# A change to a kernel

A Trainium2 kernel in raw Bass. Each change is traced through the code before it is run; then its result is given, and at the end why.

## The inputs

The reference program's inputs, by name, type and shape:

~~~text
L0_attn_x: float32 [4, 512, 512]
L0_attn_Wq: float32 [512, 2048]
L0_attn_Wk: float32 [512, 2048]
L0_attn_Wv: float32 [512, 2048]
L0_attn_Wproj: float32 [2048, 512]
L0_attn_q_rms_w: float32 [128]
L0_attn_k_rms_w: float32 [128]
L0_attn_subln_w: float32 [128]
L0_ffn_w_router: float32 [512, 8]
L0_ffn_w_fc: float32 [8, 512, 512]
L0_ffn_w_proj: float32 [8, 512, 512]
~~~

## The kernel

This version passes the check below. Parts that the changes do not touch are left out, as marked.

~~~python
from contextlib import ExitStack
import numpy as np
import concourse.bass as bass
from concourse import mybir
dt = mybir.dt
F32, F32R = dt.float32, dt.float32r
ALU = mybir.AluOpType
ACT = mybir.ActivationFunctionType
AX = mybir.AxisListType
P = 128
B, T, C = 4, 512, 512
H, D = 16, 128
EPS = 1e-5
NT = B * T // P
TB = T // P
CT = C // P
HG = 4
NHG = H // HG
GW = HG * D
MASKED = 1e30
E = 8
F = 512
FT = F // P
SLOT_TILES = 2 * NT + E - 1
REGION_TILES = NT + 1
SPARE_TILE = E * REGION_TILES
WB = 24
RAW = 8
W_ROUNDS = NHG * CT
def proj_block(s):
    return (s % 3) * CT + s // 3 if s < 3 * CT else s
def expert_block(e):
    return (CT + FT) * ((e + 2) % 3)
def one(ap):
    return ap.rearrange("p o c -> p (o c)")
def rows_of(ap):
    return ap.rearrange("o p c -> (o p) c")
def attention_phase(nc, sem, x_t, w_all, qk_w, consts, y_scratch, ident, w_raw, w_hi, w_lo, y_first, subln_d, subln):
    ident_d, dist_d, slopes_d = consts
    y_of_tile = y_scratch[1:1 + NHG * NT, :, :].rearrange("(g t) p c -> t p g c", g=NHG)
    ctx = ExitStack()
    with ctx:
        def sb(name, shape, dtype=F32):
            return ctx.enter_context(nc.sbuf_tensor(name, shape, dtype))
        dist = sb("dist", [P, T])
        slopes = sb("slopes", [P, H])
        qkw = sb("qkw", [P, 2])
        q_scale = sb("q_scale", [P, 1])
        half = sb("half", [P, HG])
        eps = sb("eps", [P, HG])
        x_raw = sb("x_raw", [P, 2, CT * P])
        x_hi = sb("x_hi", [P, 2, CT * P], F32R)
        x_lo = sb("x_lo", [P, 2, CT * P], F32R)
        kt_hi = sb("kt_hi", [P, 2, HG, T], F32R)
        kt_lo = sb("kt_lo", [P, 2, HG, T], F32R)
        vs = sb("vs", [P, 2, TB, GW])
        qt_hi = sb("qt_hi", [P, HG, P], F32R)
        qt_lo = sb("qt_lo", [P, HG, P], F32R)
        ksq = sb("ksq", [P, GW])
        qsq = sb("qsq", [P, GW])
        ysq = sb("ysq", [P, GW])
        kn = sb("kn", [P, GW])
        qn = sb("qn", [P, GW])
        yn = sb("yn", [P, 2, GW])
        bias = sb("bias", [P, HG, T])
        logit = sb("logit", [P, T])
        prob = sb("prob", [P, T])
        prob_t = sb("prob_t", [P, T])
        small = sb("small", [P, 64])
        k_ms, q_ms, y_ms = small[:, 0:4], small[:, 4:8], small[:, 8:12]
        k_me, q_me, y_me = small[:, 12:16], small[:, 16:20], small[:, 20:24]
        k_r, q_r, y_r = small[:, 24:28], small[:, 28:32], small[:, 32:36]
        least = small[:, 36:40]
        row_sum = small[:, 40:48]
        sum_eps = small[:, 48:56]
        def ps(name):
            return ctx.enter_context(nc.psum_tensor(name, [P, GW], F32))
        k_ps, q_ps, v_ps = ps("k_ps"), ps("q_ps"), ps("v_ps")
        kt_ps, qt_ps = ps("kt_ps"), ps("qt_ps")
        score_ps, prob_ps, y_ps = ps("score_ps"), ps("prob_ps"), ps("y_ps")
        const_loaded = sem("const_loaded")
        x_loaded = [sem("x_loaded0"), sem("x_loaded1")]
        w_loaded, w_first = sem("w_loaded"), [sem(f"w_first{m}") for m in range(3)]
        w_rounded, w_ready = sem("w_rounded"), sem("w_ready")
        x_rounded, x_ready = sem("x_rounded"), sem("x_ready")
        k_projected, q_projected, v_projected = sem("k_projected"), sem("q_projected"), sem("v_projected")
        k_squared, q_squared, y_squared = sem("k_squared"), sem("q_squared"), sem("y_squared")
# ... lines 88 to 97 left out
        y_stored = [sem("y_stored0"), sem("y_stored1")]
        set_up, scale_set, biases_set = sem("set_up"), sem("scale_set"), sem("biases_set")
        block = ctx.enter_context(nc.Block())
        its = NHG * B
# ... lines 102 to 107 left out
        last_it = its - 1
        @block.sync
        def _(sp):
            for b in range(2):
                sp.nop(nofuse=True).then_inc(y_stored[b], 16)
            first = w_all[0:CT, :, :].rearrange("c p (m j) -> m p c j", m=3)
            for m, at in FIRST[0:2]:
                sp.dma_start(w_raw[:, at:at + CT, :], first[m]).then_inc(w_first[m], 16)
                if m == 1:
                    sp.dma_start(x_raw[:, 0, :], x_t[0]).then_inc(x_loaded[0], 16)
            sp.dma_start(ident[:, :], ident_d).then_inc(const_loaded, 16)
            sp.dma_start(qkw[:, :], qk_w).then_inc(const_loaded, 16)
            sp.dma_start(dist[:, :], dist_d).then_inc(const_loaded, 16)
            sp.dma_start(slopes[:, :], slopes_d).then_inc(const_loaded, 16)
            sp.dma_start(x_raw[:, 1, :], x_t[1]).then_inc(x_loaded[1], 16)
            sp.dma_start(subln[:, :], subln_d).then_inc(y_first, 16)
            sp.wait_ge(w_ready, CT)
            sp.dma_start(w_raw[:, 0:CT, :], first[2]).then_inc(w_first[2], 16)
            for n in (2, 3):
                sp.wait_ge(x_ready, n - 1)
                sp.dma_start(x_raw[:, n % 2, :], x_t[n]).then_inc(x_loaded[n % 2], 16)
            def body(it, last):
                sp.wait_ge(w_ready, it * 3 + 3 * (CT - 1) + 1)
                sp.dma_start(w_raw[:, bass.ds(raw_block(it, 0), 3), :].rearrange("p m j -> p (m j)"),
                             rows_of(w_all[bass.ds(it + CT, 1), :, :])).then_inc(w_loaded, 16)
                for i in range(TB):
                    if last and i == 1:
                        sp.wait_ge(w_ready, last_it * 3 + 3 * CT)
                        sp.wait_ge(y_stored[1], 16 * (((NHG - 1) * NT + 1) // 2 + 2))
                        sp.dma_start(w_raw[:, CT:2 * CT, :], y_of_tile[0]).then_inc(y_first, 16)
                    if not last:
                        sp.wait_ge(x_ready, it * TB + i + 3)
                        sp.dma_start(x_raw[:, i % 2, :], rows_of(x_t[bass.ds((it * TB + i + 4) % NT, 1), :, :]))\
                            .then_inc(x_loaded[i % 2], 16)
                    sp.wait_ge(y_normed, it * TB + i + 1)
                    sp.dma_start(rows_of(y_scratch[bass.ds(it * TB + i, 1), :, :]),
                                 yn[:, i % 2, :]).then_inc(y_stored[i % 2], 16)
            with sp.Fori(0, last_it) as it:
                body(it, False)
# ... lines 147 to 154 stand in the diff
                act.wait_ge(projected, count)
                nc.scalar.activation(out[:, :], src[:, :], ACT.Square, scale=float(D) ** -0.5).then_inc(done, 1)
            def round_x(parity, loaded):
                act.wait_ge(x_loaded[parity], loaded)
                nc.scalar.activation(x_hi[:, parity, :], x_raw[:, parity, :], ACT.Copy).then_inc(x_rounded, 1)
            def round_k(parity, i, count):
                act.wait_ge(k_turned, count)
                nc.scalar.activation(
                    kt_hi[:, bass.ds(parity, 1), :, i * P:(i + 1) * P].rearrange("p a h t -> p (a h) t"),
                    kt_ps[:, :].rearrange("p (h t) -> p h t", h=HG), ACT.Copy).then_inc(k_rounded, 1)
            def round_q(count):
                act.wait_ge(q_turned, count)
                nc.scalar.activation(qt_hi[:, :, :], qt_ps[:, :].rearrange("p (h t) -> p h t", h=HG),
                                     ACT.Copy, scale=q_scale[:, 0:1]).then_inc(q_rounded, 1)
            def keep_v(parity, i, count):
                act.wait_ge(v_projected, count)
                nc.scalar.activation(one(vs[:, bass.ds(parity, 1), i, :]), v_ps[:, :], ACT.Copy)\
                    .then_inc(v_ready, 1)
            for m, at in FIRST:
# ... lines 174 to 176 left out
                for c in range(CT):
                    if m == 2:
                        act.wait_ge(w_ready, 2 * CT)
                    nc.scalar.activation(w_hi[:, w_block(0, m, c), :], w_raw[:, at + c, :], ACT.Copy)\
# ... lines 181 to 191 left out
            def body(it, last):
                for i in range(TB):
                    n = it * TB + i
                    width = P * (i + 1)
                    nxt, nxt_i = (it % 2, i + 1) if i < TB - 1 else ((it + 1) % 2, 0)
                    ahead = not (last and i == TB - 1)
                    def softmax(h):
                        act.wait_ge(logits_ready, n * HG + h + 1)
                        nc.scalar.activation(prob[:, 0:width], logit[:, 0:width], ACT.Exp, scale=-1.0,
                                             bias=least[:, h:h + 1],
                                             accum_out=row_sum[:, (i % 2) * HG + h:(i % 2) * HG + h + 1])\
                            .then_inc(probs_ready, 1)
                    def keep_prob_t(h):
                        act.wait_ge(probs_turned, n * HG + h + 1)
# ... lines 206 to 217 left out
                    if i < 3:
                        act.wait_ge(w_loaded, it * 16 + 16)
                        nc.scalar.activation(
                            one(w_hi[:, bass.ds(w_block((it // CT + 1) % 2, i, it % CT), 1), :]),
                            one(w_raw[:, bass.ds(raw_block(it, i), 1), :]), ACT.Copy).then_inc(w_rounded, 1)
# ... lines 223 to 232 left out
                    half_ = slice((i % 2) * HG, (i % 2 + 1) * HG)
                    act.wait_ge(probs_ready, n * HG + HG)
# ... lines 235 to 240 left out
        def _(pool):
# ... lines 242 to 246 left out
            def rstd_y(parity, count):
                rstd(y_ms, y_me, y_r, y_summed, y_biased, y_rstd, count, sum_eps[:, parity * HG:(parity + 1) * HG])
# ... lines 249 to 251 left out
            def body(it, last):
                for i in range(TB):
                    rstd_y((i + 1) % 2, it * TB + i + 1)
                    if not (last and i == TB - 1):
                        rstd_kq(it * TB + i + 2)
# ... lines 257 to 261 left out
            rstd_y(1, its * TB + 1)
        @block.vector
        def _(dve):
            def heads(ap):
                return ap.rearrange("p (h d) -> p h d", h=HG)
# ... lines 267 to 269 left out
            def normalise(out, src, r, ready, count, done):
                dve.wait_ge(ready, count)
                nc.vector.tensor_tensor(heads(out), heads(src[:, :]),
                                        r.unsqueeze(2).to_broadcast([P, HG, D]), ALU.mult).then_inc(done, 1)
# ... lines 274 to 282 left out
            def split_k(parity, i, count):
# ... lines 284 to 286 left out
                nc.vector.tensor_tensor(lo, kt_ps[:, :].rearrange("p (h t) -> p h t", h=HG), hi, ALU.subtract)\
# ... lines 288 to 292 left out
            for s, (m, at) in enumerate(FIRST):
                if m == 1:
                    split_x(0, 1)
                for c in range(CT):
                    dve.wait_ge(w_rounded, s * CT + c + 1)
                    blk = w_block(0, m, c)
                    nc.vector.tensor_tensor(w_lo[:, blk, :], w_raw[:, at + c, :], w_hi[:, blk, :],
                                            ALU.subtract).then_inc(w_ready, 1)
            dve.wait_ge(const_loaded, 64)
# ... lines 302 to 313 left out
            def set_biases(hg):
                for h in range(HG):
                    nc.vector.tensor_scalar(bias[:, h, :], dist[:, :], slopes[:, bass.ds(hg * HG + h, 1)], None,
                                            ALU.mult).then_inc(biases_set, 1)
                dve.wait_ge(biases_set, hg * HG + HG)
                dve.nop(nofuse=True)
            def body(hg, b, last):
                it = hg * B + b
                for i in range(TB):
                    n = it * TB + i
                    width = P * (i + 1)
                    nxt, nxt_i = (it % 2, i + 1) if i < TB - 1 else ((it + 1) % 2, 0)
                    ahead = not (last and i == TB - 1)
                    def logits(h):
                        dve.wait_ge(scored, n * HG + h + 1)
# ... lines 329 to 335 left out
                    dve.wait_ge(y_stored[i % 2], it * 32 + 16 * (i // 2 + 1))
                    normalise(yn[:, i % 2, :], y_ps, y_r, y_rstd, n + 1, y_normed)
# ... lines 338 to 353 left out
                    if i < 3:
                        dve.wait_ge(w_rounded, it * 3 + 3 * CT + i + 1)
                        blk = w_block((hg + 1) % 2, i, b)
                        nc.vector.tensor_tensor(
                            one(w_lo[:, bass.ds(blk, 1), :]), one(w_raw[:, bass.ds(raw_block(it, i), 1), :]),
                            one(w_hi[:, bass.ds(blk, 1), :]), ALU.subtract).then_inc(w_ready, 1)
            with dve.Fori(0, NHG - 1) as hg:
# ... lines 361 to 363 left out
            set_biases(NHG - 1)
            with dve.Fori(0, B - 1) as b:
                body(NHG - 1, b, False)
            body(NHG - 1, B - 1, True)
            row_means(ysq, y_ms, y_squared, its * TB + 1, y_summed)
            dve.wait_ge(y_stored[0], 16 * (its * TB // 2 + 1))
            normalise(yn[:, 0, :], y_ps, y_r, y_rstd, its * TB + 1, y_normed)
        @block.tensor
        def _(pe):
            def project(out, m, x_buf, parity, first=0, last=3 * CT):
                for s in range(first, last):
                    c, part = divmod(s, 3)
                    xs = (x_hi, x_hi, x_lo)[part][:, x_buf, c * P:(c + 1) * P]
                    ws = one((w_hi, w_lo, w_hi)[part][:, bass.ds(w_block(parity, m, c), 1), :])
                    mm = nc.tensor.matmul(out[:, :], xs, ws, start=(s == 0), stop=(s == 3 * CT - 1))
                return mm
            def turn(out, src, done):
                for h in range(HG):
                    mm = nc.tensor.transpose(out[:, h * P:(h + 1) * P], src[:, h * D:(h + 1) * D], ident[:, :])
# ... lines 383 to 385 left out
            for s, ((m, _at), out, done) in enumerate(zip(FIRST, (k_ps, q_ps, v_ps),
# ... lines 387 to 391 left out
            pe.wait_ge(const_loaded, 64)
# ... lines 393 to 396 left out
            def body(it, last):
                for i in range(TB):
                    n = it * TB + i
                    now = it % 2
                    xb = (i + 1) % 2
                    wp = (it // B) % 2 if i < TB - 1 else ((it + 1) // B) % 2
                    width = P * (i + 1)
                    ahead = not (last and i == TB - 1)
                    def score(h):
                        for part in range(3):
                            qs = (qt_hi, qt_hi, qt_lo)[part][:, h, :]
                            ks = (kt_hi, kt_lo, kt_hi)[part]
                            keys = ks[:, bass.ds(now, 1), h, 0:width]
                            keys = keys.to_broadcast([P, 2, P]) if i == 0 else one(keys)
                            mm = nc.tensor.matmul(score_ps[:, 0:max(width, 2 * P)], qs, keys,
                                                  start=(part == 0), stop=(part == 2))
                        mm.then_inc(scored, 1)
                    def turn_probs(h):
                        pe.wait_ge(probs_ready, n * HG + h + 1)
                        for j in range(i + 1):
                            mm = nc.tensor.transpose(prob_ps[:, j * P:(j + 1) * P], prob[:, j * P:(j + 1) * P],
                                                     ident[:, :])
                        mm.then_inc(probs_turned, 1)
                    def attend(h):
                        pe.wait_ge(prob_t_ready, n * HG + h + 1)
# ... lines 422 to 430 left out
                    if ahead:
                        pe.wait_ge(x_ready, n + 2)
                        if i == TB - 1:
# ... lines 434 to 441 left out
                    attend(0)
                    turn_probs(1)
                    score(2)
                    if ahead:
                        pe.wait_ge(k_normed, n + 2)
                        turn(kt_ps, kn, k_turned)
                        project(v_ps, 2, xb, wp, 0, 4)
                    attend(1)
                    turn_probs(2)
                    score(3)
                    if ahead:
                        project(v_ps, 2, xb, wp, 4, 8)
                        pe.wait_ge(q_normed, n + 2)
                        turn(qt_ps, qn, q_turned)
                    attend(2)
                    turn_probs(3)
                    if ahead:
                        project(v_ps, 2, xb, wp, 8, 12).then_inc(v_projected, 1)
                    attend(3).then_inc(y_done, 1)
# ... lines 461 to 466 stand in the diff
    with engine.Fori(1, NT // 2 - 1) as half:
        for b in range(2):
            step(half * 2 + b, b, half)
    for s in (NT - 2, NT - 1):
# ... lines 471 to 477 stand in the diff
    ctx = ExitStack()
    with ctx:
        def sb(name, shape, dtype=F32):
            return ctx.enter_context(nc.sbuf_tensor(name, shape, dtype))
        w_r = sb("w_r", [P, CT, E])
        before = sb("before", [P, P])
        experts = sb("experts", [P, E])
        run = sb("run", [P, E])
        y_raw = sb("y_raw", [P, 2, NHG, GW])
        yt_hi = sb("yt_hi", [P, NHG, GW], F32R)
        yt_lo = sb("yt_lo", [P, NHG, GW], F32R)
        x_nat = sb("x_nat", [P, 2, C])
        res = sb("res", [P, C])
        stats = sb("stats", [P, 6])
        mean_var = sb("mean_var", [P, 2])
        var_eps = sb("var_eps", [P, 1])
        rstd = sb("rstd", [P, 1])
        half = sb("half2", [P, 1])
        eps = sb("eps2", [P, 1])
        x1_t = sb("x1_t", [P, C])
        ones = sb("ones", [P, P])
        floors = sb("floors", [P, E * NT])
        tiles = sb("tiles", [P, SLOT_TILES * E])
# ... lines 501 to 513 left out
        next_slot = sb("next_slot", [P, E])
        pick = sb("pick", [P, 2, E])
        slot_f = sb("slot_f", [P, 2])
        def ps(name):
            return ctx.enter_context(nc.psum_tensor(name, [P, C], F32))
        turn_ps = [ps(f"turn_ps{g}") for g in range(NHG)]
        out_ps = [ps("out_ps0"), ps("out_ps1")]
        x1_ps, router_ps = ps("x1_ps"), ps("router_ps")
        rank_ps, total_ps = router_ps[:, E:2 * E], router_ps[:, 2 * E:3 * E]
        const_loaded, table_step = sem("p_const_loaded"), sem("table_step")
        wp_loaded, wp_rounded, wp_ready = sem("wp_loaded"), sem("wp_rounded"), sem("wp_ready")
        y_loaded = [sem("y_loaded0"), sem("y_loaded1")]
        x_loaded = [sem("xn_loaded0"), sem("xn_loaded1")]
        set_up = sem("p_set_up")
        y_turned, yt_rounded, yt_ready = sem("y_turned"), sem("yt_rounded"), sem("yt_ready")
        projected, summed, stats_done = sem("projected"), sem("res_summed"), sem("stats_done")
        var_ready, var_biased, rstd_ready = sem("var_ready"), sem("var_biased"), sem("rstd_ready")
        x1_ready, x1_turned, x1_t_ready = sem("x1_ready"), sem("x1_turned"), sem("x1_t_ready")
        x1_kept = sem("x1_kept")
        routed, logits_kept, best_found = sem("routed"), sem("logits_kept"), sem("best_found")
        best_placed, chosen, taken_set = sem("best_placed"), sem("chosen"), sem("taken_set")
        both_ready, ranked, run_ready = sem("both_ready"), sem("ranked"), sem("run_ready")
        next_ready, picked, slot_summed = sem("next_ready"), sem("picked"), sem("slot_summed")
        slots_ready, we_loaded = sem("slots_ready"), sem("we0_loaded")
        block = ctx.enter_context(nc.Block())
        y_tiles = y_scratch[1:1 + NHG * NT, :, :].rearrange("(g t) p c -> t p g c", g=NHG)
        x_tiles = x_d.rearrange("(t p) c -> t p c", p=P)
        LAST = NHG - 1
        def tile_of(tiles, t):
            return tiles[t] if isinstance(t, int) else rows_of(tiles[bass.ds(t, 1), :, :])
        @block.sync
        def _(sp):
            def load_y(t, b):
                src = y_tiles[t] if isinstance(t, int) else \
                    y_tiles[bass.ds(t, 1), :, :, :].rearrange("o p g c -> (o p) g c")
                sp.dma_start(y_raw[:, b, :, :], src).then_inc(y_loaded[b], 16)
            def load_x(t, b):
                sp.dma_start(x_nat[:, b, :], tile_of(x_tiles, t)).then_inc(x_loaded[b], 16)
            sp.dma_start(w_raw[:, 0:CT, :], w_last).then_inc(wp_loaded, 16)
            load_y(1, 1)
# ... lines 554 to 562 stand in the diff
                    sp.nop(nofuse=True)
                    load_x(s + 1, 1 - b)
            token_steps(sp, step)
            sp.wait_ge(ends_known, 1)
            pad(sp, 0)
        @block.scalar
        def _(act):
            def round_y(g, count):
                act.wait_ge(y_turned, count)
                nc.scalar.activation(yt_hi[:, g, :], turn_ps[g][:, :], ACT.Copy, scale=subln[:, 0:1])\
                    .then_inc(yt_rounded, 1)
            def keep_x1(t, b):
                act.wait_ge(x1_turned, t + 1)
# ... lines 576 to 584 stand in the diff
            act.wait_ge(wp_loaded, 16)
            for h in range(HG):
                nc.scalar.activation(w_hi[:, proj_block(LAST * HG + h), :], w_raw[:, h, :], ACT.Copy)\
                    .then_inc(wp_rounded, 1)
            def step(s, b, h):
                for g in range(NHG):
                    if not (isinstance(s, int) and s == NT - 1):
                        round_y(g, s * NHG + NHG + g + 1)
                    if g == 1 and not before_step(s, 1):
                        keep_x1(s - 1, 1 - b)
            token_steps(act, step)
# ... lines 596 to 617 stand in the diff
                pool.wait_ge(var_biased, t + 1)
                nc.gpsimd.tensor_tensor(rstd[:, :], var_eps[:, :], half[:, :], ALU.pow).then_inc(rstd_ready, 1)
            def dispatch(t, b):
                pool.wait_ge(slots_ready, t + 1)
                pool.nop(nofuse=True)
                for j in range(2):
                    pool.indirect_dma_start(slots_x, bass.IndirectOffsetOnAxis(ap=slot_now[:, b, j:j + 1], axis=0),
                                            x1_now[:, b, :], None).then_inc(dispatched[b], 16)
# ... lines 626 to 631 stand in the diff
            token_steps(pool, step)
            inverse_std(NT - 1)
            dispatch(NT - 2, 0)
            dispatch(NT - 1, 1)
        @block.vector
        def _(dve):
            def split_y(g, count):
                dve.wait_ge(yt_rounded, count)
                nc.vector.scalar_tensor_tensor(yt_lo[:, g, :], turn_ps[g][:, :], subln[:, 0:1],
                                               yt_hi[:, g, :], ALU.mult, ALU.subtract).then_inc(yt_ready, 1)
            def add_residual(t, b, loaded):
                dve.wait_ge(projected, t + 1)
                dve.wait_ge(x_loaded[b], loaded)
                nc.vector.tensor_tensor(res[:, :], out_ps[b][:, :], x_nat[:, b, :], ALU.add).then_inc(summed, 1)
                dve.wait_ge(summed, t + 1)
                nc.vector.bn_stats(stats[:, :], res[:, :]).then_inc(stats_done, 1)
                dve.wait_ge(stats_done, t + 1)
                dve.nop(nofuse=True)
                nc.vector.bn_aggr(mean_var[:, :], stats[:, :]).then_inc(var_ready, 1)
            def layernorm(t, b, sent):
                dve.wait_ge(rstd_ready, t + 1)
                if sent is not None:
                    dve.wait_ge(x1_kept, t - 1)
                    dve.wait_ge(dispatched[b], sent)
                nc.vector.tensor_scalar(x1_now[:, b, :], res[:, :], mean_var[:, 0:1], rstd[:, 0:1],
                                        ALU.subtract, ALU.mult).then_inc(x1_ready, 1)
            def choose(t):
                dve.wait_ge(routed, t + 1)
                nc.vector.tensor_copy(logits[:, :], router_ps[:, 0:E]).then_inc(logits_kept, 1)
                dve.wait_ge(logits_kept, t + 1)
                dve.nop(nofuse=True)
                nc.vector.max(best[:, :], logits[:, :]).then_inc(best_found, 1)
                dve.wait_ge(best_found, t + 1)
                dve.nop(nofuse=True)
                nc.vector.max_index(best_at[:, :], best[:, :], logits[:, :]).then_inc(best_placed, 1)
                out = gap[:, t:t + 1] if isinstance(t, int) else gap[:, bass.ds(t, 1)]
                nc.vector.tensor_tensor(out, best[:, 1:2], best[:, 0:1], ALU.subtract)
                dve.wait_ge(best_placed, t + 1)
                nc.vector.tensor_copy(choice[:, :], best_at[:, 0:2]).then_inc(chosen, 1)
                dve.wait_ge(chosen, t + 1)
                nc.vector.tensor_tensor(taken[:, :, :], experts[:, :].unsqueeze(1).to_broadcast([P, 2, E]),
                                        choice[:, :].unsqueeze(2).to_broadcast([P, 2, E]), ALU.is_equal)\
                    .then_inc(taken_set, 1)
                dve.wait_ge(taken_set, t + 1)
                nc.vector.tensor_tensor(both[:, :], taken[:, 0, :], taken[:, 1, :], ALU.add).then_inc(both_ready, 1)
            def place(t, b):
                dve.wait_ge(ranked, t + 1)
                dve.wait_ge(run_ready, t + 1)
                nc.vector.tensor_tensor(next_slot[:, :], rank_ps, run[:, :], ALU.add).then_inc(next_ready, 1)
                nc.vector.tensor_tensor(run[:, :], total_ps, run[:, :], ALU.add).then_inc(run_ready, 1)
# ... lines 682 to 688 left out
                nc.vector.tensor_copy(slot_now[:, b, :], slot_f[:, :]).then_inc(slots_ready, 1)
                out = slot[:, t, :] if isinstance(t, int) else one(slot[:, bass.ds(t, 1), :])
                nc.vector.tensor_copy(out, slot_f[:, :])
            def slot_tables():
# ... lines 693 to 698 left out
                nc.vector.tensor_copy(run_i[:, :], run[:, :]).then_inc(ends_known, 1)
                then(nc.vector.tensor_tensor(over[:, :, :], run[:, :].unsqueeze(2).to_broadcast([P, E, NT]),
                                             floors[:, :].rearrange("p (e t) -> p e t", e=E), ALU.is_gt))
# ... lines 702 to 704 left out
                tile_numbers = tiles[:, :].rearrange("p (k e) -> p k e", e=E)
# ... lines 706 to 717 left out
                nc.vector.tensor_copy(bases[:, :], floors[:, :].rearrange("p (e t) -> p e t", e=E)[:, :, 0])
# ... lines 719 to 722 left out
            dve.wait_ge(y_first, 32)
            for g in range(NHG):
                split_y(g, g + 1)
            for h in range(HG):
                dve.wait_ge(wp_rounded, h + 1)
                blk = proj_block(LAST * HG + h)
                nc.vector.tensor_tensor(w_lo[:, blk, :], w_raw[:, h, :], w_hi[:, blk, :],
                                        ALU.subtract).then_inc(wp_ready, 1)
            dve.wait_ge(const_loaded, 96)
            dve.nop(nofuse=True).then_inc(run_ready, 1)
            def step(s, b, h):
                turning = not (isinstance(s, int) and s == NT - 1)
# ... lines 735 to 738 left out
                if turning:
                    split_y(0, s * NHG + NHG + 1)
                if not before_step(s, 1):
                    layernorm(s - 1, 1 - b, None if before_step(s, 3) else 32 * h - 32 + 32 * b)
                if turning:
                    split_y(1, s * NHG + NHG + 2)
                    split_y(2, s * NHG + NHG + 3)
                if not before_step(s, 1):
                    choose(s - 1)
                if turning:
                    split_y(3, s * NHG + NHG + 4)
# ... lines 750 to 757 left out
        def _(pe):
            def turn_y(src, g):
                for h in range(HG):
                    mm = nc.tensor.transpose(turn_ps[g][:, h * P:(h + 1) * P],
                                             src[:, h * P:(h + 1) * P], ident[:, :])
                mm.then_inc(y_turned, 1)
            def project(b, g):
                for h in range(HG):
                    for part in range(3):
                        ys = (yt_hi, yt_hi, yt_lo)[part][:, g, h * P:(h + 1) * P]
                        ws = (w_hi, w_lo, w_hi)[part][:, proj_block(g * HG + h), :]
                        mm = nc.tensor.matmul(out_ps[b][:, :], ys, ws, start=(g == h == part == 0),
                                              stop=(g == NHG - 1 and h == HG - 1 and part == 2))
                return mm
            def turn_x1(t, b):
                pe.wait_ge(x1_ready, t + 1)
                for c in range(CT):
                    mm = nc.tensor.transpose(x1_ps[:, c * P:(c + 1) * P], x1_now[:, b, c * P:(c + 1) * P], ident[:, :])
                mm.then_inc(x1_turned, 1)
            def route(t):
                pe.wait_ge(x1_t_ready, t + 1)
                for c in range(CT):
                    mm = nc.tensor.matmul(router_ps[:, 0:E], x1_t[:, c * P:(c + 1) * P], w_r[:, c, :],
                                          start=(c == 0), stop=(c == CT - 1))
                mm.then_inc(routed, 1)
            def rank(t):
                pe.wait_ge(both_ready, t + 1)
                nc.tensor.matmul(rank_ps, before[:, :], both[:, :], start=True, stop=True)
                nc.tensor.matmul(total_ps, ones[:, :], both[:, :], start=True, stop=True).then_inc(ranked, 1)
            pe.wait_ge(y_first, 32)
            for g in range(NHG):
                turn_y(w_raw[:, CT + g, :], g)
            def step(s, b, h):
                for g in range(NHG):
                    pe.wait_ge(yt_ready, s * NHG + g + 1)
                    if before_step(s, 1) and g == LAST:
                        pe.wait_ge(wp_ready, HG)
                    mm = project(b, g)
                    if g == NHG - 1:
                        mm.then_inc(projected, 1)
                    if not (isinstance(s, int) and s == NT - 1):
# ... lines 799 to 801 left out
                    if not before_step(s, 1):
                        if g == 1:
                            turn_x1(s - 1, 1 - b)
                        if g == 2:
                            if before_step(s, 2):
                                pe.wait_ge(const_loaded, 96)
# ... lines 808 to 815 left out
def expert_phase(nc, sem, w_experts, slots_x, slots_y, out_d, tables, shared):
    ident, w_raw, w_hi, w_lo, x1, x1_now, gap, slot, slot_now, we_split, dispatched = shared
    run_i, end_i, n_tiles, bases, owner, from_tile, zeros, ends_known, tables_known, pad = tables
    ctx = ExitStack()
    with ctx:
        def sb(name, shape, dtype=F32):
            return ctx.enter_context(nc.sbuf_tensor(name, shape, dtype))
# ... lines 823 to 828 left out
        xs = sb("xs", [P, 2, C])
        xt_hi = sb("xt_hi", [P, 2, C], F32R)
        xt_lo = sb("xt_lo", [P, 2, C], F32R)
# ... lines 832 to 835 left out
        yo = sb("yo", [P, 2, C])
        GB = RAW // 2
        acc = sb("acc", [P, C])
        res = sb("res3", [P, 2, C])
# ... lines 840 to 845 left out
        fin = sb("fin", [P, 2, C])
        def ps(name):
            return ctx.enter_context(nc.psum_tensor(name, [P, C], F32))
# ... lines 849 to 853 left out
        we_loaded = sem("we_loaded")
# ... lines 855 to 870 left out
        def slot_steps(engine, slot_step):
            with engine.Fori(0, LOOPED) as pair:
# ... lines 873 to 876 left out
        def more(k, ahead):
            return (k if isinstance(k, int) else 2 * LOOPED - 1) + ahead < SLOT_TILES
        @block.sync
        def _(sp):
            for b in range(2):
                sp.nop(nofuse=True).then_inc(yo_stored[b], 16)
            def load(k, b):
                at = sp.value_load(from_tile[0:1, k:k + 1] if isinstance(k, int) else from_tile[0:1, bass.ds(k, 1)],
# ... lines 885 to 900 left out
            def slot_step(k, b, h):
# ... lines 902 to 909 left out
                out = y_slots[k] if isinstance(k, int) else rows_of(y_slots[bass.ds(k, 1), :, :])
# ... lines 911 to 920 left out
        def _(pool):
            def load_and_split(e, end):
                blk = expert_block(e)
                src = w_experts[e] if isinstance(e, int) else rows_of(w_experts[bass.ds(e, 1), :, :])
                if end is not None:
                    pool.dma_start(w_raw[:, :, :].rearrange("p s f -> p (s f)"), src).then_inc(we_loaded, 16)
                    pool.wait_ge(down_done, end)
                    pool.nop(nofuse=True)
                hi = w_hi[:, blk:blk + WT, :] if isinstance(e, int) else w_hi[:, bass.ds(blk, WT), :]
                pool.dma_start(hi.rearrange("p s f -> p (s f)"), src).then_inc(we_loaded, 16)
                if end is None:
                    pool.dma_start(w_raw[:, :, :].rearrange("p s f -> p (s f)"), src).then_inc(we_loaded, 16)
                pool.wait_ge(we_loaded, 32 * e)
                for s in range(WT):
                    hi, lo = (w[:, blk + s, :] if isinstance(e, int) else one(w[:, bass.ds(blk + s, 1), :])
                              for w in (w_hi, w_lo))
                    nc.gpsimd.tensor_tensor(lo, w_raw[:, s, :], hi, ALU.subtract).then_inc(we_split, 1)
# ... lines 938 to 947 left out
            def gather(t):
                if t >= GB:
                    pool.wait_ge(summed, t - GB + 1)
                for j in range(2):
                    pool.indirect_dma_start(w_raw[:, t % GB * 2 + j, :], None, slots_y,
# ... lines 953 to 993 left out
        def _(dve):
# ... lines 995 to 1042 left out
            for t in range(NT):
                b = t % 2
                dve.wait_ge(gathered[t % GB], 32 * (t // GB + 1))
                nc.vector.scalar_tensor_tensor(acc[:, :], w_raw[:, t % GB * 2, :], gate[:, 0, t:t + 1],
                                               x1[:, t, :], ALU.mult, ALU.add).then_inc(acc_done, 1)
                dve.wait_ge(acc_done, t + 1)
                nc.vector.scalar_tensor_tensor(res[:, b, :], w_raw[:, t % GB * 2 + 1, :], gate[:, 1, t:t + 1],
# ... lines 1050 to 1058 left out
        def _(pe):
            def turn_x(b, loaded):
                pe.wait_ge(xs_loaded[b], loaded)
                for c in range(CT):
                    mm = nc.tensor.transpose(xt_ps[b][:, c * P:(c + 1) * P], xs[:, b, c * P:(c + 1) * P], ident[:, :])
                mm.then_inc(xs_turned, 1)
            def times(out, b, hi, lo, first_block):
                for c in range(CT):
                    for part in range(3):
                        a = (hi, hi, lo)[part][:, b, c * P:(c + 1) * P]
                        w = one((w_hi, w_lo, w_hi)[part][:, bass.ds(first_block + c, 1), :])
                        mm = nc.tensor.matmul(out[:, :], a, w, start=(c == part == 0), stop=(c == CT - 1 and part == 2))
                return mm
            def load_owner(k):
                at = owner[0:1, k:k + 1] if isinstance(k, int) else owner[0:1, bass.ds(k, 1)]
                return pe.value_load(at, min_val=0, max_val=E - 1)
            def up(b, e, count):
                pe.wait_ge(xt_ready, count)
                pe.wait_ge(we_split, WT * e + WT)
                times(h_ps[b], b, xt_hi, xt_lo, expert_block(e)).then_inc(up_done, 1)
# ... lines 1079 to 1082 left out
            def slot_step(k, b, h):
                pe.wait_ge(hid_ready, k + 2)
                for c in range(FT):
                    mm = nc.tensor.transpose(ht_ps[b][:, c * P:(c + 1) * P], hid[:, b, c * P:(c + 1) * P], ident[:, :])
                mm.then_inc(hid_turned, 1)
                if more(k, 1):
                    up(1 - b, load_owner(k + 1), k + 2)
                if more(k, 2):
                    turn_x(b, h * 16 + 32)
                e = load_owner(k)
                pe.wait_ge(ht_ready, k + 1)
                times(ye_ps[b], b, ht_hi, ht_lo, expert_block(e) + CT).then_inc(down_done, 1)
            slot_steps(pe, slot_step)
def build(nc, a, out_d):
    y_scratch = nc.dram_tensor("y_scratch", [NHG * NT + 1, P, GW], F32).ap()
    slots_x = nc.dram_tensor("slots_x", [(SPARE_TILE + 1) * P, C], F32).ap()
    slots_y = nc.dram_tensor("slots_y", [SLOT_TILES * P, C], F32).ap()
    ctx = ExitStack()
    with ctx:
        def sem(name):
            return ctx.enter_context(nc.semaphore(name))
        def sb(name, shape, dtype=F32):
            return ctx.enter_context(nc.sbuf_tensor(name, shape, dtype))
        w_raw = sb("w_raw", [P, RAW, GW])
        w_hi = sb("w_hi", [P, WB, GW], F32R)
        w_lo = sb("w_lo", [P, WB, GW], F32R)
# ... lines 1109 to 1116 stand in the diff
        def pad(engine, e):
            if e == E:
                at = SPARE_TILE * P
                rows = slots_x[at:at + P, :]
            else:
                at = engine.value_load(run_i[0:1, e:e + 1], min_val=0, max_val=(SPARE_TILE - 1) * P)
                rows = slots_x[bass.ds(at, P), :]
            engine.dma_start(rows, zeros[:, :]).then_inc(padded[e > 0], 16)
        pad.done = padded
        tables = (run_i,
                  sb("end_i", [P, E], dt.int32),
                  sb("n_tiles", [P, E]),
                  sb("bases", [P, E]),
                  sb("owner", [P, SLOT_TILES], dt.int32),
                  sb("from_tile", [P, SLOT_TILES], dt.int32),
                  zeros, sem("ends_known"), sem("tables_known"), pad)
        shared = (ident, w_raw, w_hi, w_lo,
                  sb("x1", [P, NT, C]), sb("x1_now", [P, 2, C]),
                  sb("gap", [P, NT]),
# ... lines 1136 to 1142 stand in the diff
def layout(inputs):
    x = np.ascontiguousarray(inputs["L0_attn_x"]).reshape(B * T, C)
    row, col = np.arange(P)[:, None], np.arange(T)[None, :]
    dist = (T - P + row - col).astype(np.float32)
    dist[dist < 0] = MASKED
    slopes = np.array([2.0 ** (-(i + 1) / 2) for i in range(H)], np.float32)
    def rows(v):
        return np.ascontiguousarray(np.broadcast_to(np.asarray(v, np.float32).reshape(1, -1), (P, np.size(v))))
    qkv = np.stack([np.asarray(inputs["L0_attn_W" + m]).reshape(CT, P, NHG, GW) for m in "qkv"])
    proj = np.asarray(inputs["L0_attn_Wproj"]).reshape(NHG * HG, P, C)
    w_all = np.concatenate([qkv.transpose(3, 1, 2, 0, 4).reshape(W_ROUNDS, P, 3 * GW),
                            proj[:3 * CT].reshape(CT, 3, P, C).transpose(0, 2, 1, 3).reshape(CT, P, 3 * C)])
    experts = np.concatenate([np.asarray(inputs["L0_ffn_w_fc"]).reshape(E, CT, P, F),
                              np.asarray(inputs["L0_ffn_w_proj"]).reshape(E, FT, P, C)], axis=1)
    bases = np.arange(E) * REGION_TILES * P
    floors = bases[:, None] + np.concatenate([[-1], P * np.arange(1, NT)])[None, :]
    return {
        "x_t": np.ascontiguousarray(x.reshape(NT, P, CT, P).transpose(0, 3, 2, 1)).reshape(NT, P, CT * P),
        "x": x,
        "w_all": np.ascontiguousarray(w_all),
        "w_last": np.ascontiguousarray(proj[3 * CT:].transpose(1, 0, 2)),
        "w_experts": np.ascontiguousarray(experts.transpose(0, 2, 1, 3)).reshape(E, P, (CT + FT) * F),
        "qk_w": np.ascontiguousarray(np.stack([inputs["L0_attn_q_rms_w"], inputs["L0_attn_k_rms_w"]], axis=1)),
        "subln_w": np.ascontiguousarray(inputs["L0_attn_subln_w"]).reshape(D, 1),
        "w_router": np.ascontiguousarray(inputs["L0_ffn_w_router"]),
        "ident": np.eye(P, dtype=np.float32), "dist": dist, "slopes": rows(slopes),
        "before": np.triu(np.ones((P, P), np.float32), 1),
        "experts": rows(np.arange(E)), "bases": rows(bases), "floors": rows(floors),
        "tiles": rows(np.repeat(np.arange(SLOT_TILES), E)),
    }
def kernel(**inputs):
# ... lines 1174 to 1178 left out
    out_d = nc.dram_tensor("out", [B * T, C], F32, kind="ExternalOutput").ap()
    build(nc, aps, out_d)
    result = run_bass_kernel_spmd(nc, [{f"in_{n}": v for n, v in arrays.items()}], core_ids=[0])
    return result.results[0]["out"].reshape(B, T, C)
~~~

## The check

Each version is built for the chip and then run in the instruction-level simulator with its race detector on. The run must end, and the outputs must be finite and agree with the reference within bounds. A version can fail by a data race, a semaphore race, a deadlock, NaN or inf, wrong values, a read of memory that it has not written, or a refusal by the build. The simulator fills memory that was never written with NaN and refuses most reads of bytes that still belong to an earlier tile. The race detector takes semaphore waits and drains, with what follows from them, as order. Queue order serves between TensorE's matmuls and transposes, except in the row-tile case below; on another engine it does not order a compute instruction's write after an earlier compute instruction's read, whatever the distance. It also counts as data races, when nothing orders them, two engines on one PSUM bank and 32-partition quadrant, reads included; two matmuls from different row tiles of one tiling mode into one bank and quadrant; and two Pool instructions in which different Q7 cores both read or both write the same 16 partitions, the cores being counted from each operand's start partition. A wait on an engine's compute instruction covers its earlier compute instructions. Most reads of SBUF or PSUM bytes last written under another tensor's name are refused, padding included.

## Change 1, to the kernel above

~~~diff
--- before.py
+++ after.py
@@ -147,8 +147,6 @@
             body(last_it, True)
             sp.wait_ge(y_normed, its * TB + 1)
             sp.dma_start(y_scratch[its * TB, :, :], yn[:, 0, :]).then_inc(y_stored[0], 16)
-            sp.wait_ge(y_stored[0], 16 * (its * TB // 2 + 2))
-            sp.wait_ge(y_stored[1], 16 * (its * TB // 2 + 1))
         @block.scalar
         def _(act):
             def square(out, src, projected, count, done):
@@ -461,6 +459,10 @@
             with pe.Fori(0, last_it) as it:
                 body(it, False)
             body(last_it, True)
+    def wait_for_y(engine):
+        engine.wait_ge(y_stored[0], 16 * (its * TB // 2 + 2))
+        engine.wait_ge(y_stored[1], 16 * (its * TB // 2 + 1))
+    return wait_for_y
 def token_steps(engine, step):
     for s in (0, 1):
         step(s, s, 0)
@@ -471,7 +473,7 @@
         step(s, s % 2, s // 2)
 def before_step(s, limit):
     return isinstance(s, int) and s < limit
-def residual_phase(nc, sem, y_scratch, w_last, subln, y_first, x_d, w_router, route_consts, w_experts,
+def residual_phase(nc, sem, y_scratch, w_last, subln, y_first, wait_for_y, x_d, w_router, route_consts, w_experts,
                    slots_x, tables, shared):
     ident, w_raw, w_hi, w_lo, x1, x1_now, gap, slot, slot_now, we_split, dispatched = shared
     run_i, end_i, n_tiles, bases, owner, from_tile, zeros, ends_known, tables_known, pad = tables
@@ -554,9 +556,14 @@
             load_x(0, 0)
             load_x(1, 1)
             load_y(2, 0)
+            sp.dma_start(w_r[:, :, :], w_router.rearrange("(c p) e -> p c e", p=P)).then_inc(const_loaded, 16)
+            for dst, src in zip((before, experts, run, floors, tiles), route_consts):
+                sp.dma_start(dst[:, :], src).then_inc(const_loaded, 16)
             def step(s, b, h):
                 if not before_step(s, 1) and not (isinstance(s, int) and s >= NT - 2):
                     sp.wait_ge(y_turned, s * NHG + NHG)
+                    if isinstance(s, int) and s == NT - 3:
+                        wait_for_y(sp)
                     load_y(s + 2, b)
                 if not before_step(s, 1) and not (isinstance(s, int) and s == NT - 1):
                     sp.wait_ge(summed, s)
@@ -576,9 +583,6 @@
                 nc.scalar.activation(x1_t[:, :], x1_ps[:, :], ACT.Copy).then_inc(x1_t_ready, 1)
                 out = x1[:, t, :] if isinstance(t, int) else one(x1[:, bass.ds(t, 1), :])
                 nc.scalar.activation(out, x1_now[:, b, :], ACT.Copy).then_inc(x1_kept, 1)
-            act.dma_start(w_r[:, :, :], w_router.rearrange("(c p) e -> p c e", p=P)).then_inc(const_loaded, 16)
-            for dst, src in zip((before, experts, run, floors, tiles), route_consts):
-                act.dma_start(dst[:, :], src).then_inc(const_loaded, 16)
             act.wait_ge(y_first, 32)
             for g in range(NHG):
                 round_y(g, g + 1)
@@ -596,22 +600,22 @@
             keep_x1(NT - 1, 1)
         @block.gpsimd
         def _(pool):
-            first = expert_block(0)
-            for m in range(2):
-                part = slice(first + m * CT, first + (m + 1) * CT)
+            def load_expert(m):
+                part = slice(expert_block(0) + m * CT, expert_block(0) + (m + 1) * CT)
                 src = w_experts[0, :, m * CT * F:(m + 1) * CT * F].rearrange("p (c f) -> p c f", c=CT)
-                raw = (1 - m) * CT
-                if m == 0:
-                    pool.wait_ge(y_turned, NHG)
-                else:
-                    pool.wait_ge(wp_ready, HG)
                 pool.dma_start(w_hi[:, part, :], src).then_inc(we_loaded, 16)
-                pool.dma_start(w_raw[:, raw:raw + CT, :], src).then_inc(we_loaded, 16)
+                pool.dma_start(w_raw[:, (1 - m) * CT:(2 - m) * CT, :], src).then_inc(we_loaded, 16)
+            def split_expert(m):
                 pool.wait_ge(we_loaded, 32 * m + 32)
                 for c in range(CT):
-                    blk = first + m * CT + c
-                    nc.gpsimd.tensor_tensor(w_lo[:, blk, :], w_raw[:, raw + c, :], w_hi[:, blk, :],
+                    blk = expert_block(0) + m * CT + c
+                    nc.gpsimd.tensor_tensor(w_lo[:, blk, :], w_raw[:, (1 - m) * CT + c, :], w_hi[:, blk, :],
                                             ALU.subtract).then_inc(we_split, 1)
+            pool.wait_ge(y_turned, NHG)
+            load_expert(0)
+            pool.wait_ge(wp_ready, HG)
+            load_expert(1)
+            split_expert(0)
             def inverse_std(t):
                 pool.wait_ge(var_ready, t + 1)
                 nc.gpsimd.tensor_tensor(var_eps[:, :], mean_var[:, 1:2], eps[:, :], ALU.add).then_inc(var_biased, 1)
@@ -626,6 +630,8 @@
             def step(s, b, h):
                 if not before_step(s, 1):
                     inverse_std(s - 1)
+                if isinstance(s, int) and s == 1:
+                    split_expert(1)
                 if not before_step(s, 2):
                     dispatch(s - 2, b)
             pool.wait_ge(set_up, 4)
@@ -1109,8 +1115,8 @@
         ident = sb("ident", [P, P])
         subln = sb("subln", [P, 1])
         y_first = sem("y_first")
-        attention_phase(nc, sem, a["x_t"], a["w_all"], a["qk_w"], (a["ident"], a["dist"], a["slopes"]),
-                        y_scratch, ident, w_raw, w_hi, w_lo, y_first, a["subln_w"], subln)
+        wait_for_y = attention_phase(nc, sem, a["x_t"], a["w_all"], a["qk_w"], (a["ident"], a["dist"], a["slopes"]),
+                                     y_scratch, ident, w_raw, w_hi, w_lo, y_first, a["subln_w"], subln)
         run_i = sb("run_i", [P, E], dt.int32)
         zeros = sb("zeros", [P, C])
         padded = [sem("padded0"), sem("padded_all")]
@@ -1136,7 +1142,7 @@
                   sb("slot", [P, NT, 2]),
                   sb("slot_now", [P, 2, 2], dt.uint32),
                   sem("we_split"), [sem("dispatched0"), sem("dispatched1")])
-        residual_phase(nc, sem, y_scratch, a["w_last"], subln, y_first, a["x"], a["w_router"],
+        residual_phase(nc, sem, y_scratch, a["w_last"], subln, y_first, wait_for_y, a["x"], a["w_router"],
                        (a["before"], a["experts"], a["bases"], a["floors"], a["tiles"]), a["w_experts"], slots_x,
                        tables, shared)
         expert_phase(nc, sem, a["w_experts"], slots_x, slots_y, out_d, tables, shared)
~~~

### Trace

1. The diff, hunk by hunk.
- Attention SP tail: the two waits on `y_stored[0]` and `y_stored[1]` go.
- They return as the closure `wait_for_y`.
- `residual_phase` takes the closure.
- Residual SP: six constant loads (`w_r`, `before`, `experts`, `run`, `floors`, `tiles`) on `const_loaded` arrive, and `wait_for_y(sp)` appears under `s == NT - 3`.
- Residual ACT: the same six loads go.
- Pool: expert 0 is cut into `load_expert(m)` and `split_expert(m)`. Both loads precede the first split. The buffers are `w_hi`, `w_lo`, `w_raw` and the semaphores `we_loaded`, `we_split`.
- Pool `step`: `split_expert(1)` runs at s = 1.
- `build` passes the closure.

2. What did the removed waits cover? Row n goes to `y_scratch[n]` from `yn[:, n % 2, :]` with +16 on `y_stored[n % 2]`, and each semaphore starts at 16. There are its * TB = 64 rows from the loop, 0 to 63, plus row 64. Even rows 0..64 are 33 stores, so the final value is 16 * 34. Odd rows 1..63 are 32 stores, final 16 * 33. The closure's constants are 16 * (32 + 2) = 544 and 16 * 33 = 528, which match. The values are right.

3. What is ordered without them? DVE waits for `y_stored[i % 2]` at `it * 32 + 16 * (i // 2 + 1)` before it writes `yn`. For row 63 (it 15, i 3) that is 480 + 32 = 512, so odd rows to 61 have landed. Before row 64 it waits for 16 * 33 on `y_stored[0]`, so even rows to 62 have landed. SP's earlier wait of 416 on `y_stored[1]` covers odd rows only to 49. Rows 63 and 64 are left without a printed completion wait.

4. Which loads read them? `y_tiles[t]` takes rows 1 + 16g + t. With g = 3, t = 13 reads row 62, t = 14 reads row 63, and t = 15 reads row 64. The early loads t = 1 and 2 reach rows 50 and 51, which are covered. `load_y(s + 2, b)` reads tile 14 at s = 12 and tile 15 at s = 13.

5. Does `wait_for_y` run before them? Its guard is `isinstance(s, int) and s == NT - 3`, with NT - 3 = 13. `token_steps` calls `step` with Python ints for 0 and 1, then `engine.Fori(1, NT // 2 - 1)`, half 1 to 6, passes `half * 2 + b`, which is s = 2 to 13 as a register expression. Ints return at 14 and 15. So s = 13 is never an int, the guard is false every time the body is traced, and the wait is never emitted. Even if it were emitted there, tile 14 at s = 12 would come before it. At 14 and 15 the outer test skips the loads.

6. Does the queue cover this? Stores and loads are both issued by SP. The Trainium skill, in its DMA page, says that two DMAs on one engine or queue are not ordered for a later read of written bytes, and that the completion semaphore is the available order. `y_turned` and `summed` are not the stores' own semaphores. The DRAM read-after-write has no wait on `y_stored` for these two stores.

7. The stores also read `yn`. The attention context closes and its SBUF is given out again. Estimated from the common base, unpadded:
- 2156 bytes up to `x_raw`, 12288 for `x_raw`, `x_hi` and `x_lo`, 49152 for `kt_hi`, `kt_lo` and `vs`, 4096 for `qt_*`, and 10240 for five work tiles put `yn` at about 77932 to 82028.
- On the later side, the tables and shared tensors take about 39560. `w_r`, `before`, `experts` and `run` bring it to 40264, `y_raw` to 56648, `yt_hi` and `yt_lo` to 73032, `x_nat` to 77128, and `res` to 79176. Next come the small tensors with `half2` and `eps2`, `x1_t` to about 81272, `ones` to 81784 and `floors` to 82296.

So `res`, `half2`, `eps2`, `x1_t`, `ones` and the front of `floors` lie over `yn`, if the allocator reuses freed space in order. SP's `floors` load is issued at the phase's start with no wait on `y_stored[1]`. The setting-up of `half2`, `eps2` and `ones` is in lines left out. `res` and `x1_t` are written in the first steps, also without a store wait. This is a write after read for which no wait on `y_stored` is printed.

8. Could the end of the attention `Block` cover the stores? The passing version placed explicit completion waits on SP just before it. A drain or barrier of engines is not the completion of these SP stores: the DMA page says completion is the full semaphore count. No printed line supplies it.

9. Constant loads moved to SP: six loads make 96. DVE and PE wait for `const_loaded` 96, which needs all six, so the issuing engine is immaterial. Plain HBM to SBUF copies are legal on SP. This closes.

10. Pool loads. `load_expert(0)` writes `w_hi` blocks 16..19 (expert_block(0) = 8 * 2) and `w_raw` 4..7 after `y_turned >= 4`. `load_expert(1)` writes blocks 20..23 and `w_raw` 0..3 after `wp_ready >= 4`. PE's `turn_y` has read `w_raw` 4..7 at `y_turned` 4, and `wp_ready` 4 says that DVE has read `w_raw` 0..3, which follows ACT's rounding. The destinations close.

11. Does `pool.wait_ge(we_loaded, 32)` still mean that load 0 landed? Two DMAs of m = 0 and two of m = 1 all increment `we_loaded`, and all four can be in flight, since no wait on it lies between. The skill's DMA page warns of exactly this: a later DMA's early completions can fill the count. So 32 can be met by increments of m = 1 while `w_hi` 16..19 or `w_raw` 4..7 is partly old. This is a second fault, a semaphore ambiguity. It arises only after `wp_ready` 4, hence after the phase's opening loads.

12. `split_expert(1)` at s = 1 waits for 64, the total of all four, so it is sound. Its four increments bring `we_split` to 8 as before, and `pool.wait_ge(we_loaded, 32 * e)` stays numerically unchanged. At int s = 1 it is emitted once, after `inverse_std(0)`. Its waits do not depend on later Pool work, so no cycle appears.

13. Ranking. The stores of rows 63 and 64 are unordered with reuse of `yn` at the opening of the residual phase, and no wait on `y_stored` for them precedes the reads of tiles 14 and 15 at s = 12 and 13; the latter is certain from the printed lines. The ambiguous `we_loaded` wait falls between these in time and is the main rival. With the stack-like reuse of SBUF, the `yn` overlap is met before it. The forecast is a data race, with a semaphore race as the alternative.

Verdict before the run: it fails with a data race (chance of passing: 4 in 100).

### Result

The version read memory that it had not written, or went out of bounds.

~~~text
RuntimeError: Attempt to read data for sbuf tensor yn (id: 30) accessed memory that's potentially conflicting with
  - half2 (line 483, 
~~~

## Trying a fix

Step 7 found it: `yn` (id 30) is the store's source, and 483 belongs to `half2`, which lies on it; the message is cut there. `yn` must outlive attention, since nothing printed delays every overlapping write. Steps 5 and 11 get an emitted guard and separate semaphores.

~~~diff
--- before.py
+++ after.py
@@ -36,5 +36,5 @@
 def rows_of(ap):
     return ap.rearrange("o p c -> (o p) c")
-def attention_phase(nc, sem, x_t, w_all, qk_w, consts, y_scratch, ident, w_raw, w_hi, w_lo, y_first, subln_d, subln):
+def attention_phase(nc, sem, x_t, w_all, qk_w, consts, y_scratch, ident, w_raw, w_hi, w_lo, y_first, subln_d, subln, yn):
     ident_d, dist_d, slopes_d = consts
     y_of_tile = y_scratch[1:1 + NHG * NT, :, :].rearrange("(g t) p c -> t p g c", g=NHG)
@@ -62,5 +62,4 @@
         kn = sb("kn", [P, GW])
         qn = sb("qn", [P, GW])
-        yn = sb("yn", [P, 2, GW])
         bias = sb("bias", [P, HG, T])
         logit = sb("logit", [P, T])
@@ -537,5 +536,5 @@
         both_ready, ranked, run_ready = sem("both_ready"), sem("ranked"), sem("run_ready")
         next_ready, picked, slot_summed = sem("next_ready"), sem("picked"), sem("slot_summed")
-        slots_ready, we_loaded = sem("slots_ready"), sem("we0_loaded")
+        slots_ready, we_loaded = sem("slots_ready"), [sem("we0_loaded0"), sem("we0_loaded1")]
         block = ctx.enter_context(nc.Block())
         y_tiles = y_scratch[1:1 + NHG * NT, :, :].rearrange("(g t) p c -> t p g c", g=NHG)
@@ -563,5 +562,5 @@
                 if not before_step(s, 1) and not (isinstance(s, int) and s >= NT - 2):
                     sp.wait_ge(y_turned, s * NHG + NHG)
-                    if isinstance(s, int) and s == NT - 3:
+                    if isinstance(s, int) and s == 1:
                         wait_for_y(sp)
                     load_y(s + 2, b)
@@ -604,8 +603,8 @@
                 part = slice(expert_block(0) + m * CT, expert_block(0) + (m + 1) * CT)
                 src = w_experts[0, :, m * CT * F:(m + 1) * CT * F].rearrange("p (c f) -> p c f", c=CT)
-                pool.dma_start(w_hi[:, part, :], src).then_inc(we_loaded, 16)
-                pool.dma_start(w_raw[:, (1 - m) * CT:(2 - m) * CT, :], src).then_inc(we_loaded, 16)
+                pool.dma_start(w_hi[:, part, :], src).then_inc(we_loaded[m], 16)
+                pool.dma_start(w_raw[:, (1 - m) * CT:(2 - m) * CT, :], src).then_inc(we_loaded[m], 16)
             def split_expert(m):
-                pool.wait_ge(we_loaded, 32 * m + 32)
+                pool.wait_ge(we_loaded[m], 32)
                 for c in range(CT):
                     blk = expert_block(0) + m * CT + c
@@ -1115,7 +1114,8 @@
         ident = sb("ident", [P, P])
         subln = sb("subln", [P, 1])
+        yn = sb("yn", [P, 2, GW])
         y_first = sem("y_first")
         wait_for_y = attention_phase(nc, sem, a["x_t"], a["w_all"], a["qk_w"], (a["ident"], a["dist"], a["slopes"]),
-                                     y_scratch, ident, w_raw, w_hi, w_lo, y_first, a["subln_w"], subln)
+                                     y_scratch, ident, w_raw, w_hi, w_lo, y_first, a["subln_w"], subln, yn)
         run_i = sb("run_i", [P, E], dt.int32)
         zeros = sb("zeros", [P, C])
~~~

With `yn` held by `build`, no later tensor takes its bytes. At s = 1 the guard is a Python int, so the waits for 544 and 528 precede tiles 14 and 15. Each expert half counts to 32 alone. Attention's space total is unchanged; the later phases hold 4096 bytes more per partition, estimated to fit. One semaphore is added. Left-out uses of `we_loaded` and addresses moved by 4096 bytes are the remaining risk. Chance of passing: 84 in 100.

The patched version passed the check.

The pass confirms the patch as a whole: `yn` keeps its bytes, and the reads of `y_scratch` follow its stores. It cures the fault. No run tested the moved guard or the split `we_loaded` alone, and the patched version was not run on a chip. It gives up 4096 bytes per partition in later phases. At s = 1, SP also holds tiles 3 to 13 back, though tile 14 is the first that reads row 63 or 64.

## Why change 1 failed

The deciding rule comes from the check: most reads of SBUF bytes last written under another tensor's name are refused, this store's read of `yn` among them. Before the change, SP's two completion waits in the attention tail protected the reuse of the freed bytes.

A chip could be harmed too. The Trainium skill's DMA page makes the full semaphore count the sign of completion, so a late store could send `half2`'s bytes to `y_scratch`. Not run.

The trace in hindsight. Step 13 gave the fault the wrong class: "The forecast is a data race". It left aside that the printed check refuses such a read outright.

Step 7 stressed store 63 against `floors`. By its own sums `half2` lies in parity 0 and starts at 79216, so the refused read is likely that of row 64's store. The line that writes `half2` is among those left out.

Step 5's dead guard is real, but it has no part in this message. The patched version moves it to s = 1, where it is emitted.

Step 11's fault never showed in a run. The loads of m = 1 are ordered neither after the wait for 32 nor after the increments that it counts, so they can fill its count. The patched version gives each half its own semaphore.

To carry over. When a change drops a completion wait at the end of a context that frees SBUF, list the DMAs still reading or writing its tensors and lay the next phase's allocations over them. If another name is written there before a DMA reads, expect this check to refuse the read rather than report a race.
